# A change to a kernel

A Trainium2 kernel in Tile for eight cores. Each change is traced through the code before it is run; then its result is given, and at the end why.

## The inputs

From the reference program:

~~~python
kernel_name = 'mk_seq_postln_d1_jaxref_r4_756a73'
~~~

The reference program's inputs, by name, type and shape, before any split over the cores:

~~~text
L0_attn_batch: bfloat16 [16, 1024, 256]
L0_attn_W_qkv: bfloat16 [256, 768]
L0_attn_u_qkv: bfloat16 [768]
L0_attn_sigma_qkv: bfloat16 [1]
L0_attn_W_proj: bfloat16 [256, 256]
L0_attn_u_proj: bfloat16 [256]
L0_attn_sigma_proj: bfloat16 [1]
L0_ffn_weight_fp8: bfloat16 [256, 256]
L0_ffn_bias: bfloat16 [256]
L0_ffn_input_scale: bfloat16 [1]
L0_ffn_weight_scale: bfloat16 [1]
~~~

## The kernel

This version passes the check below. Parts that the changes do not touch are left out, as marked.

~~~python
import numpy as np
import concourse.bass as bass
from concourse.kernels.custom_comms.mesh import tile_mesh_allgather_device
from concourse import mybir
from concourse.libnrt import PhysicalAddress, get_dma_mask_from_physical, logical_to_physical_core_id
F32 = mybir.dt.float32
BF16 = mybir.dt.bfloat16
I32 = mybir.dt.int32
ALU = mybir.AluOpType
ACTF = mybir.ActivationFunctionType
P = 128
D = 256
HEADS = 16
SEQ = 1024
NB = 2
NT = SEQ // P
EPS = 1e-5
CHUNKS = [(0, 0, 4), (1, 0, 4), (0, 4, 4), (1, 4, 2), (1, 6, 1), (1, 7, 1)]
CAPS = (1, 2, 2)
PEW = "pe"
TAIL_PRI = {"last": 0, "guard": 1}
PELAT = 1.2
DVE_AHEAD = 0.9
def input_shard_spec():
    return {"L0_attn_batch": (("core_a", "core_b", "hbm"), None, None)}
def chunk_units(supers, qt0, nqt):
    stream = []
    for si, sup in enumerate(supers):
        pairs = [(g, a) for g, sh in sup for a in (4 * sh, 4 * sh + 2)]
        tails = []
        for g, a in pairs:
            for j in range(nqt):
                rest = [[("F", si, (g, a + e), qt0 + j, qt0 + q) for q in range(j + 1, nqt)] for e in range(2)]
                d = [("D", si, (g, a), qt0 + j)]
                stream += rest[0] + rest[1] + d if j == 1 and nqt == 4 else d + rest[0] + rest[1]
                tails.append(((g, a), qt0 + j))
        stream += [("T", si, tails[i:i + 2]) for i in range(0, len(tails), 2)]
        stream += [("F", si, (g, a + e), kt, qt0 + j) for g, a in pairs for e in range(2) for kt in range(qt0)
                   for j in range(nqt)]
    return [stream[c:c + 4] for c in range(0, len(stream), 4)]
def kernel(tc, ins, outs):
    nc = tc.nc
# ... lines 43 to 49 left out
    with contextlib.ExitStack() as st:
        cpool = st.enter_context(tc.tile_pool(name="const", bufs=1))
        work = st.enter_context(tc.tile_pool(name="work", bufs=2))
        ppool = st.enter_context(tc.tile_pool(name="pp", bufs=9))
        spsum = st.enter_context(tc.tile_pool(name="spsum", bufs=1, space=bass.MemoryType.PSUM))
        mpsum = st.enter_context(tc.tile_pool(name="mpsum", bufs=3, space=bass.MemoryType.PSUM))
        xs = cpool.tile([P, NB * NT, D], BF16, name="xs")
        ident = cpool.tile([P, P], BF16, name="ident")
        par = cpool.tile([P, 8], F32, name="par")
        wqkv = cpool.tile([P, 2, 3 * D], BF16, name="wqkv")
        uq = cpool.tile([1, 3 * D], BF16, name="uq")
        wp = cpool.tile([P, 2, D], BF16, name="wp")
        up = cpool.tile([P, D], BF16, name="up")
        wf = cpool.tile([P, 2, D], BF16, name="wf")
        bias = cpool.tile([P, D], BF16, name="bias")
        scal = cpool.tile([P, 4], BF16, name="scal")
# ... lines 66 to 76 left out
        zero = cpool.tile([P, 512], BF16, name="zero")
        nc.vector.memset(zero[:], 0.0)
        warm = cpool.tile([P, 1], F32, name="warm")
        nc.vector.memset(warm[:], 0.0)
        nc.scalar.activation(warm[:], warm[:], ACTF.Exp)
        ones = cpool.tile([P, P], F32, name="ones")
        nc.vector.memset(ones[:], 1.0)
        nc.sync.dma_start(out=xs[:, 8:12, :], in_=xsrc[:, 8:12, :])
        kA = cpool.tile([P, 4, 2, NB * SEQ], BF16, name="kA")
        kD = cpool.tile([P, 4, 2, NB * NT, 4, 64], BF16, name="kD")
        kAz = kA[:].rearrange("p a g t -> p (a g) t")
        kDz = kD[:].rearrange("p a g (n t) x w -> p (a g) n (t x w)", t=2)
        def clear_k(blk):
            nc.sync.dma_start(out=kAz[:, :, blk * 512:(blk + 1) * 512],
                              in_=zero[:].unsqueeze(1).to_broadcast([P, 8, 512]))
            for n in range(2):
                nc.sync.dma_start(out=kDz[:, :, 2 * blk + n, :], in_=zero[:].unsqueeze(1).to_broadcast([P, 8, 512]))
        def k_full(g, a, t):
            if a % 2 == 0:
                return kA[:, a // 2, g, t * P:(t + 1) * P]
            return kD[:, a // 2, g, t, 1:3, :].rearrange("p x w -> p (x w)")
        ones_b = cpool.tile([1, P], BF16, name="ones_b")
# ... lines 99 to 108 left out
        flags = cpool.tile([P, 8, 1], F32, name="flags")
        recs = cpool.tile([P, NB * NT * HEADS], F32, name="recs")
        rec_pos = [0]
        half = cpool.tile([P, 4], F32, name="half")
        nc.gpsimd.memset(half[:], 0.5)
        mhalf = cpool.tile([P, 4], F32, name="mhalf")
        nc.gpsimd.memset(mhalf[:], -0.5)
        xTs = {}
        def new_xT(blk):
            xTs[blk] = work.tile([P, 2, 512], BF16, tag="xT", name="xT")
        new_xT(0)
        qT = cpool.tile([P, 2, NB * SEQ], BF16, name="qT")
        v17 = cpool.tile([P, NB * NT, 2, 8, 17], BF16, name="v17")
        vlo = [cpool.tile([P, 4, 2, 8, 17], BF16, name=f"vlo{i}") for i in range(2)]
        vhi = [cpool.tile([P, 4, 2, 8, 17], BF16, name=f"vhi{i}") for i in range(2)]
# ... lines 124 to 127 left out
        tri = cpool.tile([P, 64], BF16, name="tri")
        nc.gpsimd.memset(tri[:], 1.0)
        for lo in (0, 64):
            nc.gpsimd.affine_select(out=tri[lo:lo + 64], in_=tri[lo:lo + 64], pattern=[[1, 64]], compare_op=ALU.is_ge,
                                    fill=0.0, base=0, channel_multiplier=-1)
        def split_v(blk):
            ts = slice(4 * blk, 4 * blk + 4)
            for dst, lo, o in ((vlo[blk // 2], 0, (0, 64)), (vhi[blk // 2], 64, (64, 0))):
                for r in range(2):
                    nc.sync.dma_start(out=dst[o[r]:o[r] + 64, :, r], in_=v17[lo:lo + 64, ts, r])
        osb = xs
        every = [nc.dram_tensor(f"every{ci}", [P, 7, c[2], D], BF16) for ci, c in enumerate(CHUNKS)]
        def sigma(w, u, ncols, nm, pool, tag, act):
            wu = cpool.tile([P, 2], F32, name=f"wu_{nm}")
            for c in (1, 0):
                junk = work.tile([P, 3 * D], BF16, tag="junk", name="junk", bufs=1)
# ... lines 144 to 146 left out
            wub = cpool.tile([P, 2], BF16, name=f"wub_{nm}")
# ... lines 148 to 150 left out
            ps = pool.tile([P, 512], F32, tag=tag, name="sig_ps")
# ... lines 152 to 156 left out
            sq = cpool.tile([P, 2], F32, name=f"sq_{nm}")
            rsb = cpool.tile([P, 8], F32, name=f"rsb_{nm}")
# ... lines 159 to 169 left out
            tot = pool.tile([P, 512], F32, tag=tag, name="sig_tot")
            nc.tensor.matmul(tot[:, 0:2], lhsT=ones[:], rhs=sq[:], start=True, stop=True)
            yield PEW
            r = cpool.tile([P, 1], F32, name=f"r_{nm}")
# ... lines 174 to 176 left out
            ratio = cpool.tile([P, 1], F32, name=f"ratio_{nm}")
# ... lines 178 to 181 left out
        def k_mm(blk, g, pool, tag):
            kp = pool.tile([P, 512], F32, tag=tag, name="k_ps")
            for h in range(2):
                nc.tensor.matmul(kp[:], lhsT=wqkv[:, h, D + g * P:D + (g + 1) * P], rhs=xTs[blk][:, h, :],
                                 start=(h == 0), stop=(h == 1))
            kf = work.tile([P, 512], BF16, tag="kf", name="kf")
            return kp, kf
        def k_mask(blk, g, kf, which):
            tok = slice(blk * 512, (blk + 1) * 512)
            ts = slice(blk * 4, blk * 4 + 4)
            for a in which:
                for o, i in k_dst(a, g, tok, ts, slice(0, P), kf):
                    nc.vector.tensor_scalar(o, i, par[:, a:a + 1], None, op0=ALU.mult)
        def k_dst(a, g, tok, ts, ps, kf):
            if a % 2 == 0:
                yield kD[ps, a // 2, g, ts, 0:4:3, :], kf[ps, :].rearrange("p (t x w) -> p t x w", x=2, w=64)
                yield kA[ps, a // 2, g, tok], kf[ps, :]
            else:
                yield kD[ps, a // 2, g, ts, 1:3, :].rearrange("p t x w -> p t (x w)"), kf[ps, :].rearrange("p (t w) -> p t w", w=P)
        def q_mm(blk, g, pool, tag):
            qp = pool.tile([P, 512], F32, tag=tag, name="q_ps")
            for h in range(2):
                nc.tensor.matmul(qp[:], lhsT=wqkv[:, h, g * P:(g + 1) * P], rhs=xTs[blk][:, h, :],
                                 start=(h == 0), stop=(h == 1))
            return qp
        def q_ev(blk, g, qp):
            tok = slice(blk * 512, (blk + 1) * 512)
            nc.vector.tensor_scalar(qT[:, g, tok], qp[:], qsc[:], None, op0=ALU.mult)
        def v_part(blk, tt, pool, tag, act):
            t0 = blk * 4
            vp = pool.tile([P, 2, D], F32, tag=tag, name="v_ps")
            for t in range(2):
                a = (tt * 2 + t) * P
                for h in range(2):
                    nc.tensor.matmul(vp[:, t, :], lhsT=xTs[blk][:, h, a:a + P], rhs=wqkv[:, h, 2 * D:3 * D],
                                     start=(h == 0), stop=(h == 1))
            yield PEW
            vv = vp[:].rearrange("p t (i r e) -> p t r i e", r=2, e=16)
            for t in range(2):
                nc.vector.tensor_copy(v17[:, t0 + tt * 2 + t, :, :, 0:16], vv[:, t])
            if tt == 1:
                split_v(blk)
            yield (2.0 if blk == 3 else -1.0), 0.7, True
        hooks = {}
        def mask_gen(blk, g, kf):
            for a in range(0, 8, 2):
                k_mask(blk, g, kf, (a, a + 1))
                yield 0, 0.8
        def kq_gen(blk, g):
            kp, kf = k_mm(blk, g, mpsum, "m")
            yield PEW
            nc.vector.tensor_copy(kf[:], kp[:])
            if blk in (1, 3):
                tok = slice(blk * 512, (blk + 1) * 512)
                for a in range(8):
                    for o, i in k_dst(a, g, tok, slice(blk * 4, blk * 4 + 4), slice(16 * a, 16 * a + 16), kf):
                        if len(i.shape) == 4:
                            for y_ in range(2):
                                nc.sync.dma_start(out=o[:, :, y_, :], in_=i[:, :, y_, :])
                        else:
                            nc.sync.dma_start(out=o, in_=i)
            else:
                hooks["spawn"](f"mask{blk}_{g}", mask_gen(blk, g, kf))
            yield (2.0 if blk == 3 else -1.0), 0.66, True
            qp = q_mm(blk, g, mpsum, "m")
            yield PEW
            q_ev(blk, g, qp)
            yield (2.0 if blk == 3 else -1.0), 0.66, True
        def qkv_gen(blk):
            t0 = blk * 4
            new_xT(blk)
            tp = mpsum.tile([P, 2, 512], BF16, tag="m", name="xt_ps")
            for h in range(2):
                for t in range(4):
                    nc.tensor.transpose(tp[:, h, t * P:(t + 1) * P], xs[:, t0 + t, h * P:(h + 1) * P], ident[:])
            yield PEW
            for h in range(2):
                nc.vector.tensor_copy(xTs[blk][:, h, :], tp[:, h, :])
            yield 0.2, 1.2, True
            for g in range(2):
                yield from kq_gen(blk, g)
        def v_gen(blk):
            for tt in range(2):
                yield from v_part(blk, tt, mpsum, "m", False)
        M_ALL = {mybir.EngineType.PE, mybir.EngineType.Activation, mybir.EngineType.DVE, mybir.EngineType.SP}
        order = st.enter_context(tc.manual_schedule(engines=M_ALL))
        ub = spsum.tile([P, 2, 512], F32, tag="s2", name="ub")
        ub = ub[:].rearrange("p c w -> p (c w)")
        wps = mpsum.tile([P, 512], F32, tag="m", name="wps")
        ub = ub[:, 0:3 * D]
        def keep_warm(ps, n, cols):
            for _ in range(n):
                nc.tensor.matmul(ps[:, 0:cols], lhsT=zero[:, 0:P], rhs=zero[:, 0:cols], start=True, stop=True,
                                 skip_group_check=True)
# ... lines 276 to 280 left out
        xt_a = spsum.tile([P, 2, 512], F32, tag="s1", name="xt_a")
        xt_b = spsum.tile([P, 1, 512], F32, tag="s0", name="xt_b")
        sg = sigma(wqkv, ub, 3 * D, "qkv", mpsum, "m", True)
        q0 = cpool.tile([P, 512], BF16, name="q0")
        sig2 = cpool.tile([P, 1], F32, name="sig2")
        qsc = cpool.tile([P, 1], F32, name="qsc")
# ... lines 287 to 307 left out
        def start_rest():
            nc.vector.tensor_scalar(qT[:, 0, 0:512], q0[:], qsc[:], None, op0=ALU.mult)
            k_mask(0, 0, kf0, (4, 5, 6, 7))
        def rest0():
            yield from kq_gen(0, 1)
        s12 = cpool.tile([P, 1], F32, name="s12")
        sc_f = cpool.tile([P, 4], F32, name="sc_f")
        inv_is = cpool.tile([P, 1], F32, name="inv_is")
        eps2 = cpool.tile([P, 1], F32, name="eps2")
        is2 = cpool.tile([P, 1], F32, name="is2")
        eis2 = cpool.tile([P, 1], F32, name="eis2")
        tail = [False]
        bias_z = cpool.tile([P, D], F32, name="bias_z")
        wfT = cpool.tile([P, 2, D], BF16, name="wfT")
        fsc = sc_f[:, 3:4]
        def prep():
            yield from sigma(wp, up[:], D, "proj", mpsum, "m", False)
            nc.vector.tensor_copy(sc_f[:], scal[:])
            r12 = cpool.tile([P, 1], F32, name="r12")
            root = cpool.tile([P, 1], F32, name="root12")
            nc.vector.tensor_tensor(r12[:], rat["qkv"][:], rat["proj"][:], op=ALU.mult)
            nc.gpsimd.tensor_tensor(root[:], r12[:], half[:, 0:1], op=ALU.pow)
            yield 1.8, 0.3
            nc.vector.scalar_tensor_tensor(out=s12[:], in0=root[:], scalar=sc_f[:, 0:1], in1=sc_f[:, 1:2], op0=ALU.mult, op1=ALU.mult)
            ais = cpool.tile([P, 1], F32, name="ais")
            nc.vector.scalar_tensor_tensor(out=ais[:], in0=sc_f[:, 2:3], scalar=-1.0, in1=sc_f[:, 2:3], op0=ALU.mult, op1=ALU.max)
            nc.vector.reciprocal(inv_is[:], ais[:])
            nc.vector.tensor_tensor(is2[:], ais[:], ais[:], op=ALU.mult)
            nc.vector.tensor_scalar(eis2[:], is2[:], EPS, None, op0=ALU.mult)
            nc.vector.scalar_tensor_tensor(out=eps2[:], in0=inv_is[:], scalar=EPS, in1=inv_is[:], op0=ALU.mult, op1=ALU.mult)
            nc.vector.tensor_scalar(bias_z[:], bias[:], inv_is[:], None, op0=ALU.mult)
            yield 0.2, 1.0, True
            wft_ps = mpsum.tile([P, 2, D], BF16, tag="m", name="wft_ps")
            for i in range(2):
                for o in range(2):
                    nc.tensor.transpose(wft_ps[:, i, o * P:(o + 1) * P], wf[:, o, i * P:(i + 1) * P], ident[:])
            yield PEW
            nc.vector.tensor_copy(wfT[:], wft_ps[:])
            yield 0.2, 0.4
        class Chunk:
            pass
        def make_chunk(ci, b, qt0, nqt):
            ch = Chunk()
            ch.ci, ch.b, ch.qt0, ch.nqt = ci, b, qt0, nqt
            ch.attn = work.tile([P, 4, D], BF16, tag="attn", name="attn", bufs=4)
            hgs = [(0, 0), (0, 1), (1, 0), (1, 1)]
            per = {1: 2, 2: 2, 3: 2, 4: 1}[nqt]
            ch.supers = [hgs[i:i + per] for i in range(0, 4, per)]
            ch.units = []
            ch.avt = {}
            ch.left = {}
            ch.units = chunk_units(ch.supers, qt0, nqt)
            for u in ch.units:
                for blk in u:
                    ch.left[blk[1]] = ch.left.get(blk[1], 0) + 1
            return ch
# ... lines 364 to 367 left out
        def emit_qk(G):
            ch = G.ch
            G.s_ps = spsum.tile([P, G.cap, 512], F32, tag="s%d" % G.slot, name="s_ps")
            def qcols(g, c0, n):
                return q0[:, c0:c0 + n] if G.raw else qT[:, g, c0:c0 + n]
            for i, u in enumerate(G.us):
                segs = []
                for c, blk in enumerate(u):
                    if blk[0] == "F":
                        _, _, (g, a), kt, qt = blk
                        key = (g, a, kt)
                        if segs and segs[-1][0] == key and segs[-1][1] + segs[-1][2] == qt:
                            segs[-1][2] += 1
                        else:
                            segs.append([key, qt, 1, c])
                    else:
                        segs.append([blk, None, None, c])
                for key, qlo, nq, c in segs:
                    o = G.s_ps[:, i, c * P:]
                    if qlo is not None:
                        g, a, kt = key
                        nc.tensor.matmul(o[:, 0:nq * P], lhsT=k_full(g, a, ch.b * NT + kt),
                                         rhs=qcols(g, ch.b * SEQ + qlo * P, nq * P), start=True, stop=True)
                    elif key[0] == "D":
                        _, _, (g, a), t = key
                        tok = ch.b * SEQ + t * P
                        lhsT = kD[:, a // 2, g, ch.b * NT + t, 0:2, :].rearrange("p x w -> p (x w)")
                        nc.tensor.matmul(o[:, 0:P], lhsT=lhsT, rhs=qcols(g, tok, P), start=True, stop=True)
                    else:
                        for x, ((g, a), t) in enumerate(key[2]):
                            tok = ch.b * SEQ + t * P + 64
                            lhsT = kD[:, a // 2, g, ch.b * NT + t, 2:4, :].rearrange("p x w -> p (x w)")
                            nc.tensor.matmul(o[:, 64 * x:64 * x + 64], lhsT=lhsT, rhs=qcols(g, tok, 64),
                                             start=True, stop=True)
        def emit_exp(G):
            n = len(G.us)
            p_sb = ppool.tile([P, 2, 512], BF16, tag="p", name="p_sb")
# ... lines 405 to 422 left out
        def emit_av(G):
            ch = G.ch
            nqt, qt0, b = ch.nqt, ch.qt0, ch.b
            evs = []
            for i, u in enumerate(G.us):
                for c, blk in enumerate(u):
                    si = blk[1]
                    first = si not in ch.avt
                    if first:
                        ch.avt[si] = mpsum.tile([P, nqt, len(ch.supers[si]), 4, 17], F32, tag="m", name="av_ps")
                    av = ch.avt[si]
                    ch.left[si] -= 1
                    last = ch.left[si] == 0
                    p_blk = G.p_sb[:, i, c * P:(c + 1) * P]
                    if blk[0] == "F":
                        _, _, (g, a), kt, qt = blk
                        gi = ch.supers[si].index((g, a // 4))
                        nc.tensor.matmul(av[:, qt - qt0, gi, a % 4, :], lhsT=p_blk,
                                         rhs=v17[:, b * NT + kt, a % 2, 4 * g + a // 2, :],
                                         start=first, stop=last, skip_group_check=True)
                    elif blk[0] == "D":
                        _, _, (g, a), t = blk
                        gi = ch.supers[si].index((g, a // 4))
                        nc.tensor.matmul(av[:, t - qt0, gi, a % 4:a % 4 + 2, :], lhsT=p_blk,
                                         rhs=vlo[b][:, t % 4, :, 4 * g + a // 2, :],
                                         start=first, stop=last, skip_group_check=True)
                    else:
                        for x, ((g, a), t) in enumerate(blk[2]):
                            gi = ch.supers[si].index((g, a // 4))
                            nc.tensor.matmul(av[64:128, t - qt0, gi, a % 4:a % 4 + 2, :],
                                             lhsT=p_blk[:, 64 * x:64 * x + 64],
                                             rhs=vhi[b][:, t % 4, :, 4 * g + a // 2, :],
                                             start=False, stop=last and x == len(blk[2]) - 1, skip_group_check=True)
                    if last:
                        evs.append((ch, si, av))
            return evs
        def evacuate(ch, si, av):
            nqt = ch.nqt
            attn_v = ch.attn[:].rearrange("p t (g s x e) -> p t g s x e", g=2, s=2, x=4)
# ... lines 462 to 481 left out
        def post(ci, b, qt0, nqt, attn, exch=True):
            t0 = b * NT + qt0
            aT_ps = mpsum.tile([P, 2, 512], BF16, tag="m", name="aT_ps")
# ... lines 485 to 487 left out
            aT = work.tile([P, 2, 256], BF16, tag="aT", name="aT", bufs=4)
            yield PEW
            nc.vector.tensor_copy(aT[:, :, :nqt * P], aT_ps[:, :, :nqt * P])
            yield 0.2, 0.07 + 0.13 * nqt, True
            y = work.tile([P, 2, D], F32, tag="y", name="y", bufs=4)
            mv = work.tile([P, 4, 2], F32, tag="mv", name="mv", bufs=4)
            rstd = work.tile([P, 4], F32, tag="rstd", name="rstd", bufs=4)
            x1 = y
            def norm_stats(src, extra):
                bss = []
                for t in range(nqt):
                    bs = work.tile([P, 6], F32, tag="bs", name="bs", bufs=8)
                    nc.vector.bn_stats(out=bs[:], in_=src[:, t, :])
                    bss.append(bs)
                    yield 0, 0.335
                for t in range(nqt):
                    nc.vector.bn_aggr(out=mv[:, t, :], in_=bss[t][:])
                if tail[0]:
                    if extra:
                        nc.scalar.activation(rstd[:, :nqt], mv[:, :nqt, 1], ACTF.Sqrt, bias=eis2[:], scale=is2[:])
                    else:
                        nc.scalar.activation(rstd[:, :nqt], mv[:, :nqt, 1], ACTF.Sqrt, bias=eps2[:])
                    yield 0.5, 0.1
                    nc.vector.reciprocal(rstd[:, :nqt], rstd[:, :nqt])
                    return
                if extra:
                    nc.vector.tensor_scalar(rstd[:, :nqt], mv[:, :nqt, 1], EPS, is2[:], op0=ALU.add, op1=ALU.mult)
                else:
                    nc.vector.tensor_scalar(rstd[:, :nqt], mv[:, :nqt, 1], eps2[:], None, op0=ALU.add)
                nc.gpsimd.tensor_tensor(rstd[:, :nqt], rstd[:, :nqt], mhalf[:, :nqt], op=ALU.pow)
                yield 1.8, 0.45
            for tt in range(0, nqt, 2):
                n = min(2, nqt - tt)
                pj = mpsum.tile([P, 2, D], F32, tag="m", name="pj")
# ... lines 522 to 526 left out
                nc.vector.scalar_tensor_tensor(
                    out=y[:, tt:tt + n, :], in0=pj[:, :n, :], scalar=s12[:], in1=xs[:, t0 + tt:t0 + tt + n, :],
                    op0=ALU.mult, op1=ALU.add)
                yield 0, 0.13 + 0.27 * n
            yield from norm_stats(y, True)
            xq = work.tile([P, 2, D], BF16, tag="xq", name="xq", bufs=4)
            pairs = [slice(t, min(t + 2, nqt)) for t in range(0, nqt, 2)]
            mags = [work.tile([P, 2, D], F32, tag="mag", name="mag") for _ in pairs]
            rqs = [work.tile([P, 2, D], F32, tag="rq", name="rq") for _ in pairs]
# ... lines 536 to 561 left out
            qT_ps = mpsum.tile([P, 2, 512], BF16, tag="m", name="qT_ps")
            for h in range(2):
                for t in range(nqt):
                    nc.tensor.transpose(qT_ps[:, h, t * P:(t + 1) * P], xq[:, t, h * P:(h + 1) * P], ident[:])
            xqT = work.tile([P, 2, 256], BF16, tag="xqT", name="xqT", bufs=4)
            yield PEW
            nc.vector.tensor_scalar(xqT[:, :, :nqt * P], qT_ps[:, :, :nqt * P], 448.0, -448.0, op0=ALU.min, op1=ALU.max)
            yield 0.2, 0.07 + 0.13 * nqt, True
            for tt in range(0, nqt, 2):
                n = min(2, nqt - tt)
                fp = mpsum.tile([P, 2, D], F32, tag="m", name="fp")
# ... lines 573 to 588 left out
        with tc.collective(replica_groups=[list(range(8))], shared_outs=[e[:] for e in every] + [flags[:]], sems=len(CHUNKS) + 1) as cc:
            def exchange(ci, b, qt0, nqt):
                t0 = b * NT + qt0
                sl = slice(t0, t0 + nqt)
                for arm in tc.SwitchCoreId([mybir.EngineType.Pool, mybir.EngineType.SP], n=128):
# ... lines 594 to 599 left out
                    else:
                        cc.wait_entry_barrier(synchronizes=[every[ci][:]])
                        total = sum(bin(get_dma_mask_from_physical(
                            logical_to_physical_core_id(base + r, arm.node_id_4), root.phys)).count("1") for r in range(1, 8))
                        cc.wait_inc(cc.sems[ci], total, acquire=[every[ci][:]])
                        nc.sync.dma_start(out=outv[0, b, :, qt0:qt0 + nqt, :], in_=osb[:, sl, :])
                        for t in range(nqt):
# ... lines 607 to 611 left out
            now = [0.0]
            def add(name, gen, pe=True):
                ent = Ent()
                ent.gen, ent.name, ent.ready, ent.pe, ent.wait = gen, name, now[0], pe, False
                fill.append(ent)
                names[name] = ent
            def spawn(name, gen):
                add(name, gen, False)
                fill.insert(0, fill.pop())
            hooks["spawn"] = spawn
            after = {"rest0": "", "mask0": "", "mask2": "", "qkv2": "rest0", "v2": "qkv2", "qkv1": "v2", "v1": "qkv1", "prep": "v2", "qkv3": "v1", "v3": "qkv3"}
            dve = [0.0]
            evict = [0.0]
            pes = [0.0]
            def step(ent):
                try:
                    y_ = next(ent.gen)
                except StopIteration:
                    fill.remove(ent)
                    names.pop(ent.name, None)
                    dve[0] = max(dve[0], now[0]) + 0.4
                    return
                if y_ is PEW:
                    ent.wait, ent.pe, ent.ready = True, False, now[0] + (0.65 if tail[0] else PELAT)
                else:
                    dve[0] = max(dve[0], now[0]) + y_[1]
                    if ent.wait:
                        evict[0] = dve[0]
                    ent.wait = False
                    ent.ready = dve[0] + y_[0]
                    ent.pe = len(y_) > 2 and y_[2]
            def run_fill(room):
                while True:
                    busy = any(e.wait for e in fill) + len(evacs) + (evict[0] > now[0] + 0.3)
                    for ent in sorted(fill, key=lambda e: not e.wait):
                        if after.get(ent.name.split("_")[0], "prep") in names:
                            continue
                        if ent.pe:
                            if busy <= room and pes[0] >= 1 and ent.ready <= now[0] + 0.4:
                                pes[0] = 0
                                step(ent)
                                break
                        elif ent.ready <= max(now[0], dve[0]) and dve[0] < now[0] + DVE_AHEAD:
                            step(ent)
                            break
                    else:
                        return
            def drain(name):
                while name in names:
                    step(names[name])
                for nm in [n for n in names if n.startswith("mask")]:
                    while nm in names:
                        step(names[nm])
            seq = []
            for ci, (b, qt0, nqt) in enumerate(CHUNKS):
                chunks[ci] = ch = make_chunk(ci, b, qt0, nqt)
                for u in ch.units:
                    if seq and seq[-1].ch is ch and len(seq[-1].us) < seq[-1].cap:
                        seq[-1].us.append(u)
                    else:
                        G = Grp()
# ... lines 673 to 676 left out
            for G in seq:
                G.starts = any((G.ch.ci, blk[1]) != last_si for u in G.us for blk in u)
                last_si = (G.ch.ci, G.us[-1][-1][1])
            need = {1: "qkv2", 2: "qkv1", 3: "qkv3"}
            def qk(i):
                if i >= len(seq):
                    return
                G = seq[i]
                if G is not seq[0] and G.ch is not seq[i - 1].ch and G.ch.ci in need:
                    drain(need[G.ch.ci])
                if G.ch.ci == 0 and any(blk[1] > 1 for u in G.us for blk in u):
                    drain("rest0")
                emit_qk(G)
            add("rest0", rest0())
            add("qkv2", qkv_gen(2))
            add("v2", v_gen(2))
            add("prep", prep(), False)
            add("qkv1", qkv_gen(1))
            add("v1", v_gen(1))
            add("qkv3", qkv_gen(3))
            add("v3", v_gen(3))
            AHEAD, LAG = 3, 3
            nbad = cpool.tile([P, 2], F32, name="nbad")
            mine = cpool.tile([P, 1], F32, name="mine")
            nrec = NB * NT * HEADS
            nlast = CHUNKS[-1][2] * HEADS
            def guard_early():
                for i, lo, hi in ((0, 0, nrec - nlast),):
                    lim = work.tile([P, 256], F32, tag="lim", name="lim", bufs=1)
                    nc.vector.tensor_scalar(lim[:, lo:hi], recs[:, lo:hi], 1e-20, 1e20, op0=ALU.max, op1=ALU.min)
                    yield 0, 0.1
                    nc.vector.scalar_tensor_tensor(out=lim[:, lo:hi], in0=lim[:, lo:hi], scalar=1.0, in1=recs[:, lo:hi],
                                                   op0=ALU.mult, op1=ALU.not_equal, accum_out=nbad[:, i:i + 1])
                    yield 0, 0.1
            evacs = []
            def av_step(j):
                if seq[j].ch.ci in need:
                    drain(need[seq[j].ch.ci].replace("qk", ""))
                for ev in emit_av(seq[j]):
                    evacs.append([now[0] + 0.9, ev, None])
                pch = seq[j].ch
                if j + 1 < len(seq) and seq[j + 1].ch is not pch:
                    evacs[-1][2] = (pch, seq[j + 1].ch is seq[-1].ch)
            def flush(all_=False):
                while evacs and (all_ or evacs[0][0] <= now[0]):
                    _, ev, done = evacs.pop(0)
                    dve[0] = max(dve[0], now[0]) + evacuate(*ev)
                    if done:
                        pch, near_end = done
                        for o in range(0, pch.nqt, 2):
                            gen = post(pch.ci, pch.b, pch.qt0 + o, min(2, pch.nqt - o), pch.attn[:, o:, :], o + 2 >= pch.nqt)
                            add(f"post{pch.ci}_{o}", gen)
                            fill[-1].ready = dve[0] + 0.2
                        if near_end:
                            add("guard0", guard_early(), False)
# ... lines 732 to 738 left out
            for i, G in enumerate(seq):
# ... lines 740 to 742 left out
                if i in (1, 2):
                    for _ in v_part(0, i - 1, mpsum, "m", False):
                        pass
                    if i == 2:
                        clear_k(1)
                        clear_k(3)
                flush()
                while i >= 6 and avp <= i - (LAG if seq[avp].diag or seq[avp].ch.ci < 3 else 1):
                    av_step(avp)
                    avp += 1
                if i >= len(seq) - 2:
                    if i == len(seq) - 2:
                        tail_ps = spsum.tile([P, seq[i - 1].cap, 512], F32, tag="s%d" % seq[i - 1].slot, name="tail_ps")
                    keep_warm(tail_ps[:, 0, :], 4, 256)
                if i > 1:
                    pes[0] += len(G.us) / (1.5 if "qkv1" in names else 2.5)
                    nxt = seq[avp:avp + 2]
                    run_fill(1 if not any(g.starts for g in nxt) else 0)
            for j in range(avp, len(seq)):
                av_step(j)
            flush(True)
            tail[0] = True
            def guard():
                for i, lo, hi in ((1, nrec - nlast, nrec),):
                    lim = work.tile([P, 256], F32, tag="lim", name="lim", bufs=1)
# ... lines 768 to 772 left out
                fps = mpsum.tile([P, 512], F32, tag="m", name="flag_ps")
# ... lines 774 to 777 left out
                cc.remote_dma_broadcast_einops(flags[:], mine[:], remote_sem=cc.sems[len(CHUNKS)], repeat="R p f -> S p R f")
                cc.wait_inc(cc.sems[len(CHUNKS)], 16, acquire=[flags[:]])
                yield 0, 0.1
            nc.scalar.activation(warm[:], ones[:, 0:1], ACTF.Sqrt)
# ... lines 782 to 787 left out
            while fill:
                order_ = sorted(fill, key=lambda e: TAIL_PRI.get(e.name, 2))
                ent = next((e for e in order_ if e.ready <= dve[0]), None)
                if ent is not order_[0] and ent is not None and not ent.pe and order_[0].ready < dve[0] + 0.2:
                    ent = None
                if ent is None:
                    dve[0] = min(e.ready for e in order_ if e.ready > dve[0])
# ... lines 795 to 801 left out
            fsum = cpool.tile([P, 1], F32, name="fsum")
            flag = cpool.tile([P, 1], I32, name="flag")
            nc.vector.tensor_reduce(fsum[:], flags[:, :, 0], axis=mybir.AxisListType.X, op=ALU.add)
            nc.vector.tensor_scalar(flag[:], fsum[:], 0.0, 1.0, op0=ALU.add, op1=ALU.min)
        def careful():
            tail[0] = False
            nc.sync.dma_start(out=xs[:], in_=xsrc[:, :, :])
            neg = cpool.tile([P, P], F32, name="neg")
# ... lines 810 to 812 left out
            for b in range(NB):
                for qt0 in (0, 4):
                    attn = work.tile([P, 4, D], BF16, tag="attn", name="attn", bufs=4)
                    for j in range(4):
# ... lines 817 to 819 left out
                        for h in range(HEADS):
                            g, a = h // 8, h % 8
                            sp = spsum.tile([P, 2, 512], F32, tag="s1", name="sp")
# ... lines 823 to 832 left out
                            mx = work.tile([P, 1], F32, tag="mx", name="mx")
                            nc.vector.tensor_reduce(mx[:], sf[:, 0:n], axis=mybir.AxisListType.X, op=ALU.max)
                            nc.vector.tensor_scalar(mx[:], mx[:], -1.0, None, op0=ALU.mult)
                            pr = ppool.tile([P, 2, 512], BF16, tag="p", name="pr")
                            pf = pr[:].rearrange("p c w -> p (c w)")
                            nc.scalar.activation(pf[:, 0:n], sf[:, 0:n], ACTF.Exp, bias=mx[:])
                            pt = spsum.tile([P, 8, P], BF16, tag="s0", name="pt")
                            for k in range(qt + 1):
                                nc.tensor.transpose(pt[:, k, :], pf[:, k * P:(k + 1) * P], ident[:])
                            pts = ppool.tile([P, 8, P], BF16, tag="p", name="pts")
                            nc.vector.tensor_copy(pts[:, 0:qt + 1, :], pt[:, 0:qt + 1, :])
                            ov = mpsum.tile([P, 512], F32, tag="m", name="ov")
# ... lines 845 to 847 left out
                            rc = work.tile([P, 1], F32, tag="rc", name="rc")
# ... lines 849 to 854 left out
        with tc.If(bad > 0):
            careful()
            all_o = nc.dram_tensor("all_o", [8, P, NB * NT, D], BF16)
            my_o = nc.dram_tensor("my_o", [P, NB * NT, D], BF16)
# ... lines 859 to 864 left out
~~~

## The check

Each version is built for the chip and then run in the instruction-level simulator with its race detector on. The run must end, and the outputs must be finite and agree with the reference within bounds. A version can fail by a data race, a semaphore race, a deadlock, NaN or inf, wrong values, a read of memory that it has not written, or a refusal by the build. The simulator fills memory that was never written with NaN and refuses most reads of bytes that still belong to an earlier tile. Tile gives a tile its slot at its first write; tiles of one tag take their slots in the order in which the code first writes them, while other ready work may be reordered; a deadlock over slots is found when the kernel is built.

## Change 1, to the kernel above

~~~diff
--- before.py
+++ after.py
@@ -15,7 +15,7 @@
 NB = 2
 NT = SEQ // P
 EPS = 1e-5
-CHUNKS = [(0, 0, 4), (1, 0, 4), (0, 4, 4), (1, 4, 2), (1, 6, 1), (1, 7, 1)]
+CHUNKS = [(0, 0, 4), (0, 4, 4), (1, 0, 4), (1, 4, 2), (1, 6, 1), (1, 7, 1)]
 CAPS = (1, 2, 2)
 PEW = "pe"
 TAIL_PRI = {"last": 0, "guard": 1}
@@ -27,16 +27,16 @@
     stream = []
     for si, sup in enumerate(supers):
         pairs = [(g, a) for g, sh in sup for a in (4 * sh, 4 * sh + 2)]
+        stream += [("F", si, (g, a + e), kt, qt0 + j) for g, a in pairs for e in range(2) for kt in range(qt0)
+                   for j in range(nqt)]
         tails = []
         for g, a in pairs:
             for j in range(nqt):
-                rest = [[("F", si, (g, a + e), qt0 + j, qt0 + q) for q in range(j + 1, nqt)] for e in range(2)]
+                rest = [("F", si, (g, a + e), qt0 + j, qt0 + q) for e in range(2) for q in range(j + 1, nqt)]
                 d = [("D", si, (g, a), qt0 + j)]
-                stream += rest[0] + rest[1] + d if j == 1 and nqt == 4 else d + rest[0] + rest[1]
+                stream += rest + d if j == 1 and nqt == 4 else d + rest
                 tails.append(((g, a), qt0 + j))
         stream += [("T", si, tails[i:i + 2]) for i in range(0, len(tails), 2)]
-        stream += [("F", si, (g, a + e), kt, qt0 + j) for g, a in pairs for e in range(2) for kt in range(qt0)
-                   for j in range(nqt)]
     return [stream[c:c + 4] for c in range(0, len(stream), 4)]
 def kernel(tc, ins, outs):
     nc = tc.nc
@@ -132,8 +132,11 @@
                                     fill=0.0, base=0, channel_multiplier=-1)
         def split_v(blk):
             ts = slice(4 * blk, 4 * blk + 4)
-            for dst, lo, o in ((vlo[blk // 2], 0, (0, 64)), (vhi[blk // 2], 64, (64, 0))):
+            for dst, lo, o in ((vlo[blk % 2], 0, (0, 64)), (vhi[blk % 2], 64, (64, 0))):
                 for r in range(2):
+                    if blk == 0 and o[r] == lo:
+                        nc.vector.tensor_copy(dst[lo:lo + 64, :, r], v17[lo:lo + 64, ts, r])
+                        continue
                     nc.sync.dma_start(out=dst[o[r]:o[r] + 64, :, r], in_=v17[lo:lo + 64, ts, r])
         osb = xs
         every = [nc.dram_tensor(f"every{ci}", [P, 7, c[2], D], BF16) for ci, c in enumerate(CHUNKS)]
@@ -221,17 +224,19 @@
                 nc.vector.tensor_copy(v17[:, t0 + tt * 2 + t, :, :, 0:16], vv[:, t])
             if tt == 1:
                 split_v(blk)
-            yield (2.0 if blk == 3 else -1.0), 0.7, True
+                if blk < 2:
+                    clear_k(blk + 2)
+            yield (2.0 if blk > 1 else -1.0), 0.7, True
         hooks = {}
         def mask_gen(blk, g, kf):
             for a in range(0, 8, 2):
                 k_mask(blk, g, kf, (a, a + 1))
                 yield 0, 0.8
-        def kq_gen(blk, g):
+        def k_gen(blk, g):
             kp, kf = k_mm(blk, g, mpsum, "m")
             yield PEW
             nc.vector.tensor_copy(kf[:], kp[:])
-            if blk in (1, 3):
+            if blk > 1:
                 tok = slice(blk * 512, (blk + 1) * 512)
                 for a in range(8):
                     for o, i in k_dst(a, g, tok, slice(blk * 4, blk * 4 + 4), slice(16 * a, 16 * a + 16), kf):
@@ -242,12 +247,13 @@
                             nc.sync.dma_start(out=o, in_=i)
             else:
                 hooks["spawn"](f"mask{blk}_{g}", mask_gen(blk, g, kf))
-            yield (2.0 if blk == 3 else -1.0), 0.66, True
+            yield (2.0 if blk > 1 else -1.0), 0.66, True
+        def q_part(blk, g):
             qp = q_mm(blk, g, mpsum, "m")
             yield PEW
             q_ev(blk, g, qp)
-            yield (2.0 if blk == 3 else -1.0), 0.66, True
-        def qkv_gen(blk):
+            yield (2.0 if blk > 1 else -1.0), 0.66, True
+        def q_gen(blk):
             t0 = blk * 4
             new_xT(blk)
             tp = mpsum.tile([P, 2, 512], BF16, tag="m", name="xt_ps")
@@ -259,7 +265,7 @@
                 nc.vector.tensor_copy(xTs[blk][:, h, :], tp[:, h, :])
             yield 0.2, 1.2, True
             for g in range(2):
-                yield from kq_gen(blk, g)
+                yield from q_part(blk, g)
         def v_gen(blk):
             for tt in range(2):
                 yield from v_part(blk, tt, mpsum, "m", False)
@@ -309,7 +315,8 @@
             nc.vector.tensor_scalar(qT[:, 0, 0:512], q0[:], qsc[:], None, op0=ALU.mult)
             k_mask(0, 0, kf0, (4, 5, 6, 7))
         def rest0():
-            yield from kq_gen(0, 1)
+            yield from k_gen(0, 1)
+            yield from q_part(0, 1)
         s12 = cpool.tile([P, 1], F32, name="s12")
         sc_f = cpool.tile([P, 4], F32, name="sc_f")
         inv_is = cpool.tile([P, 1], F32, name="inv_is")
@@ -444,14 +451,14 @@
                         _, _, (g, a), t = blk
                         gi = ch.supers[si].index((g, a // 4))
                         nc.tensor.matmul(av[:, t - qt0, gi, a % 4:a % 4 + 2, :], lhsT=p_blk,
-                                         rhs=vlo[b][:, t % 4, :, 4 * g + a // 2, :],
+                                         rhs=vlo[t // 4][:, t % 4, :, 4 * g + a // 2, :],
                                          start=first, stop=last, skip_group_check=True)
                     else:
                         for x, ((g, a), t) in enumerate(blk[2]):
                             gi = ch.supers[si].index((g, a // 4))
                             nc.tensor.matmul(av[64:128, t - qt0, gi, a % 4:a % 4 + 2, :],
                                              lhsT=p_blk[:, 64 * x:64 * x + 64],
-                                             rhs=vhi[b][:, t % 4, :, 4 * g + a // 2, :],
+                                             rhs=vhi[t // 4][:, t % 4, :, 4 * g + a // 2, :],
                                              start=False, stop=last and x == len(blk[2]) - 1, skip_group_check=True)
                     if last:
                         evs.append((ch, si, av))
@@ -485,11 +492,11 @@
             for h in range(2):
                 for t in range(nqt):
                     nc.tensor.transpose(aT_ps[:, h, t * P:(t + 1) * P], attn[:, t, h * P:(h + 1) * P], ident[:])
-            aT = work.tile([P, 2, 256], BF16, tag="aT", name="aT", bufs=4)
+            aT = work.tile([P, 2, 256], BF16, tag="aT", name="aT", bufs=3)
             yield PEW
             nc.vector.tensor_copy(aT[:, :, :nqt * P], aT_ps[:, :, :nqt * P])
             yield 0.2, 0.07 + 0.13 * nqt, True
-            y = work.tile([P, 2, D], F32, tag="y", name="y", bufs=4)
+            y = work.tile([P, 2, D], F32, tag="y", name="y", bufs=3)
             mv = work.tile([P, 4, 2], F32, tag="mv", name="mv", bufs=4)
             rstd = work.tile([P, 4], F32, tag="rstd", name="rstd", bufs=4)
             x1 = y
@@ -529,10 +536,10 @@
                     op0=ALU.mult, op1=ALU.add)
                 yield 0, 0.13 + 0.27 * n
             yield from norm_stats(y, True)
-            xq = work.tile([P, 2, D], BF16, tag="xq", name="xq", bufs=4)
+            xq = work.tile([P, 2, D], BF16, tag="xq", name="xq", bufs=3)
             pairs = [slice(t, min(t + 2, nqt)) for t in range(0, nqt, 2)]
-            mags = [work.tile([P, 2, D], F32, tag="mag", name="mag") for _ in pairs]
-            rqs = [work.tile([P, 2, D], F32, tag="rq", name="rq") for _ in pairs]
+            mags = [work.tile([P, 2, D], F32, tag="mag", name="mag", bufs=3) for _ in pairs]
+            rqs = [work.tile([P, 2, D], F32, tag="rq", name="rq", bufs=3) for _ in pairs]
             for t in range(nqt):
                 nc.vector.tensor_scalar(x1[:, t, :], y[:, t, :], mv[:, t, 0:1], rstd[:, t:t + 1],
                                         op0=ALU.subtract, op1=ALU.mult)
@@ -563,7 +570,7 @@
             for h in range(2):
                 for t in range(nqt):
                     nc.tensor.transpose(qT_ps[:, h, t * P:(t + 1) * P], xq[:, t, h * P:(h + 1) * P], ident[:])
-            xqT = work.tile([P, 2, 256], BF16, tag="xqT", name="xqT", bufs=4)
+            xqT = work.tile([P, 2, 256], BF16, tag="xqT", name="xqT", bufs=3)
             yield PEW
             nc.vector.tensor_scalar(xqT[:, :, :nqt * P], qT_ps[:, :, :nqt * P], 448.0, -448.0, op0=ALU.min, op1=ALU.max)
             yield 0.2, 0.07 + 0.13 * nqt, True
@@ -619,11 +626,22 @@
                 add(name, gen, False)
                 fill.insert(0, fill.pop())
             hooks["spawn"] = spawn
-            after = {"rest0": "", "mask0": "", "mask2": "", "qkv2": "rest0", "v2": "qkv2", "qkv1": "v2", "v1": "qkv1", "prep": "v2", "qkv3": "v1", "v3": "qkv3"}
+            chain = ["rest0", "q1", "k1_0", "v1", "k1_1", "prep", "q2", "k2_0", "k2_1", "v2", "q3", "k3_0", "k3_1", "v3"]
+            def blocked(name):
+                if name.startswith("mask"):
+                    return False
+                if name in chain:
+                    return any(n in names for n in chain[:chain.index(name)])
+                if name in started or name == "guard0":
+                    return False
+                return "prep" in names or sum(n in names for n in started) > 1
+            started = set()
             dve = [0.0]
             evict = [0.0]
             pes = [0.0]
             def step(ent):
+                if ent.name.startswith("post"):
+                    started.add(ent.name)
                 try:
                     y_ = next(ent.gen)
                 except StopIteration:
@@ -644,7 +662,7 @@
                 while True:
                     busy = any(e.wait for e in fill) + len(evacs) + (evict[0] > now[0] + 0.3)
                     for ent in sorted(fill, key=lambda e: not e.wait):
-                        if after.get(ent.name.split("_")[0], "prep") in names:
+                        if blocked(ent.name):
                             continue
                         if ent.pe:
                             if busy <= room and pes[0] >= 1 and ent.ready <= now[0] + 0.4:
@@ -657,11 +675,38 @@
                     else:
                         return
             def drain(name):
+                if name in chain:
+                    if name not in names:
+                        return
+                    for n in chain[:chain.index(name)]:
+                        while n in names:
+                            step(names[n])
                 while name in names:
                     step(names[name])
                 for nm in [n for n in names if n.startswith("mask")]:
                     while nm in names:
                         step(names[nm])
+            def blk_of(ch, t):
+                return 2 * ch.b + t // 4
+            def drain_qk(G):
+                for u in G.us:
+                    for blk in u:
+                        if blk[0] == "T":
+                            (g, a), t = blk[2][0]
+                            kt = qt = t
+                        else:
+                            g, kt, qt = blk[2][0], blk[3], blk[-1]
+                        if G.ch.ci == 0:
+                            if g == 1:
+                                drain("rest0")
+                        else:
+                            drain("q%d" % blk_of(G.ch, qt))
+                            drain("k%d_%d" % (blk_of(G.ch, kt), g))
+            def drain_av(G):
+                for u in G.us:
+                    for blk in u:
+                        t = blk[2][0][1] if blk[0] == "T" else blk[3]
+                        drain("v%d" % blk_of(G.ch, t))
             seq = []
             for ci, (b, qt0, nqt) in enumerate(CHUNKS):
                 chunks[ci] = ch = make_chunk(ci, b, qt0, nqt)
@@ -677,24 +722,18 @@
             for G in seq:
                 G.starts = any((G.ch.ci, blk[1]) != last_si for u in G.us for blk in u)
                 last_si = (G.ch.ci, G.us[-1][-1][1])
-            need = {1: "qkv2", 2: "qkv1", 3: "qkv3"}
             def qk(i):
-                if i >= len(seq):
-                    return
-                G = seq[i]
-                if G is not seq[0] and G.ch is not seq[i - 1].ch and G.ch.ci in need:
-                    drain(need[G.ch.ci])
-                if G.ch.ci == 0 and any(blk[1] > 1 for u in G.us for blk in u):
-                    drain("rest0")
-                emit_qk(G)
+                if i < len(seq):
+                    drain_qk(seq[i])
+                    emit_qk(seq[i])
             add("rest0", rest0())
-            add("qkv2", qkv_gen(2))
-            add("v2", v_gen(2))
+            for blk in (1, 2, 3):
+                add(f"q{blk}", q_gen(blk))
+                for g in range(2):
+                    add(f"k{blk}_{g}", k_gen(blk, g))
+                add(f"v{blk}", v_gen(blk))
             add("prep", prep(), False)
-            add("qkv1", qkv_gen(1))
-            add("v1", v_gen(1))
-            add("qkv3", qkv_gen(3))
-            add("v3", v_gen(3))
+            fill.sort(key=lambda e: chain.index(e.name))
             AHEAD, LAG = 3, 3
             nbad = cpool.tile([P, 2], F32, name="nbad")
             mine = cpool.tile([P, 1], F32, name="mine")
@@ -710,8 +749,7 @@
                     yield 0, 0.1
             evacs = []
             def av_step(j):
-                if seq[j].ch.ci in need:
-                    drain(need[seq[j].ch.ci].replace("qk", ""))
+                drain_av(seq[j])
                 for ev in emit_av(seq[j]):
                     evacs.append([now[0] + 0.9, ev, None])
                 pch = seq[j].ch
@@ -743,9 +781,6 @@
                 if i in (1, 2):
                     for _ in v_part(0, i - 1, mpsum, "m", False):
                         pass
-                    if i == 2:
-                        clear_k(1)
-                        clear_k(3)
                 flush()
                 while i >= 6 and avp <= i - (LAG if seq[avp].diag or seq[avp].ch.ci < 3 else 1):
                     av_step(avp)
@@ -755,7 +790,7 @@
                         tail_ps = spsum.tile([P, seq[i - 1].cap, 512], F32, tag="s%d" % seq[i - 1].slot, name="tail_ps")
                     keep_warm(tail_ps[:, 0, :], 4, 256)
                 if i > 1:
-                    pes[0] += len(G.us) / (1.5 if "qkv1" in names else 2.5)
+                    pes[0] += len(G.us) / (1.5 if "k1_1" in names else 2.5)
                     nxt = seq[avp:avp + 2]
                     run_fill(1 if not any(g.starts for g in nxt) else 0)
             for j in range(avp, len(seq)):
@@ -787,6 +822,7 @@
             idle = [1, 5, 1]
             while fill:
                 order_ = sorted(fill, key=lambda e: TAIL_PRI.get(e.name, 2))
+                order_ = [e for e in order_ if TAIL_PRI.get(e.name, 2) < 2 or not blocked(e.name)]
                 ent = next((e for e in order_ if e.ready <= dve[0]), None)
                 if ent is not order_[0] and ent is not None and not ent.pe and order_[0].ready < dve[0] + 0.2:
                     ent = None
~~~

### Trace

1. The diff in order.
 - `CHUNKS`: batch 0's second half moves to position 1. `every{ci}` and the exchange follow `ci`.
 - `chunk_units`: off-diagonal F blocks now precede the D/F/T blocks. `rest` is flattened.
 - `split_v`: buffers `vlo`/`vhi` are chosen by `blk % 2`. Two of block 0's four copies become VectorE copies.
 - `v_part`: calls `clear_k(blk + 2)`. Blocks above 1 get the 2.0 delay.
 - `kq_gen` splits into `k_gen` and `q_part`; `qkv_gen` becomes `q_gen`. Blocks 2 and 3 use DMA masks, blocks 0 and 1 VectorE masks.
 - `emit_av`: reads `vlo[t // 4]`, `vhi[t // 4]`.
 - `post`: `aT`, `y`, `xq`, `xqT` go from 4 to 3 slots, `mag`, `rq` from 2 to 3.
 - Scheduler: `chain`, `blocked`, `started`, a new `drain`, `drain_qk`, `drain_av`. The `clear_k` calls at `i == 2` go, and the tail loop filters by `blocked`.

2. Does the buffer parity match its reader? Block is 2b + t//4, with t in 0..7, so blk % 2 = t//4. Block 2 (b=1, t=0..3) is written to `vlo[0]` and read as `vlo[0]`; block 3 uses `vlo[1]`. The destination partitions and r do not depend on blk, so the zero halves stay untouched. Indices agree.

3. Is `vlo[0]` overwritten by block 2 before chunk 0 has read it in program order? Chunk 0 has 4 supers of 32 + 4 = 36 blocks, that is 36 units, about 22 groups. Its last AV is issued near i = 25. `v2` sits behind `q1`, `k1_0`, `v1`, `k1_1`, `prep`, `q2`, `k2_0`, `k2_1`; about twenty PE steps, at most roughly one per group and each waiting on an eviction. That lies far beyond i = 25. For `vlo[1]`, chunk 1 has 4 × (64 + 36) / 4 = 100 units, about 60 groups, ending near i = 85. `v3` needs at least twelve more PE steps after `v2`, at the slower `/ 2.5` allowance. A forced `v3` comes only from chunk 3's `drain_av`, after every AV of chunk 1. Tile's WAR tracking then orders the DMA. Closed by distance rather than by an explicit guard.

4. VectorE copies in `split_v(0)`: `vlo` has lo=0, o[0]=0; `vhi` has lo=64, o[0]=64. Both have source and destination on the same partitions, shapes [64,4,8,17]. r=1 keeps the DMA that shifts partitions. Legal.

5. Are zeros present before the partial writes of K? `k_gen` writes 16-partition slices for blocks 2 and 3. `clear_k(2)` is emitted at `v_part(0, 1)`, which is at i = 2; `clear_k(3)` in `v1`. `k2_0` and `k3_0` come after `v1` in `chain`, so the clears precede. Blocks 0 and 1 get all 128 partitions from `k_mask`: even a fill `kA` and x = 0 and 3 of `kD`, odd a fill x = 1 and 2. Covered without a clear.

6. Does the new `drain` leave masks pending? `if name not in names: return` skips the mask loop when, say, `k1_0` is gone but `mask1_0` is not. Followed: chunk 1's diagonal starts at unit 36 + 16 = 52, near group 31, emitted near i = 28. Before that, every F block with kt < 4 calls `drain("k0_0")`, and "k0_0" is not in `chain`, so it falls through and empties all masks. `drain_av` with "v0" does the same for chunk 0 and for chunk 1's F blocks. Only a mask spawned in the last fill before a diagonal group, with `k1_0` also removed there, could escape. Removal costs another PE allotment, and the spawned mask stands first in `fill`. Super 0 needs only a = 0..3. The window is at most very narrow.

7. `drain_qk` indices: D gives kt = qt = t through `blk[3]` and `blk[-1]`; F gives kt, qt; T takes its first tail, whose partner has the same g and block. Chunk 0 needs only "rest0" for g = 1. Right.

8. PSUM accumulation with F first: the Trainium skill on PSUM says that `first_mm` clears the bits of the whole bank on the quadrants written. The first F writes 128 partitions, so all four quadrants clear. Later F and D have start False and overwrite or add by bit. T writes 64:128 after the D of the same columns. `last` now falls on T, which carries `stop=last and x == ...`. Holds.

9. Unit alignment: 64 F per super in chunks 1 and 3 keeps D at a unit start. Chunk 4 has 48 + 6 = 54 per super, giving DDDD, TTFF, and later FFDD, DDTT. Chunk 5 has 56 + 6. `emit_exp` is partly left out, so its treatment is not judged; mixed units of these kinds existed in the old stream, where super 1 began at offset 54.

10. `xT` has 2 slots: `q2` reuses block 0's, `q3` block 1's. The strict chain puts `k1_1` and `v1` before `q2`, and `v2` before `q3`. `kf` has 2 slots: `k2_0` needs `mask1_0` or `mask1_1` fully issued; `prep` and `q2` stand between, and the mask drains of step 6 too. No cycle seen.

11. Post slots: at most 2 started posts pass `blocked`, and "last" in the tail bypasses it, giving 3 live sets against 3 slots. A fourth live set would be needed for a cycle over these slots. `attn` has 4 slots for 6 chunks: chunk 4's evacuation needs chunk 0's transposes, which `blocked` lets start once `prep` has left; `prep` leaves at the latest at chunk 2's `drain("q2")`, and the posts themselves are not forced there. Space: minus 1+2+1+1 KiB, plus 2+2 KiB, so it shrinks.

12. Can a forced drain meet three full "m" slots? An open AV plus two waiting posts would block the drained matmul on PE, with the freeing VectorE operations issued later. Before `prep` ends no post runs, so the drains of `rest0`, `q1`, `k1_0`, `v1` meet one AV and perhaps one pending evacuation. Later, chain entries precede posts in `fill` and estimates put `q2` and `k2` ahead of need; `q3`, `k3`, `v3` are closer. `run_fill(0)` near a new super also limits waiting posts. Not shown to occur, not excluded.

13. Tail loop: a post is blocked only while two started ones are in `names`, and those are unblocked, so `order_` is not empty. `fill.sort` sees only names of `chain`.

14. Weighing: no printed line gives a certain failure. The riskiest new access is the reuse of `vlo[0]` by block 2, closed by `chain` order. The remaining doubts are a PSUM slot cycle in a late drain, found at build, and the narrow mask window. A pass is the likelier forecast.

Verdict before the run: it passes the check (chance of passing: 69 in 100).

### Result

The version passed the check.

## Why change 1 passed

A near version deadlocked:

~~~text
concourse.bass_interp.DeadlockException: Deadlock detected!
Tile y_3208 (needed by I-3224, InstTensorScalarPtr from kernel.py::534) is waiting for a slot of tag 'y' (without tag= or offset=, a tile's tag is its name) of pool 'work' (bufs=4); all of that tag's slots are held by y_2407, y_2768, y_2930, y_2970.
If the tiles on a line above must be live at the same time, raise bufs= for their tag or give some of them another tag.
Core 0, ins I-3244, InstTensorScalarPtr from kernel.py::591 deadlocked waiting for instruction I-3224, InstTensorScalarPtr from kernel.py::534 to start in instruction I-3244
[cut]
~~~

From that version to this one (the hunks that bear on the fault; 2 others are left out):

~~~diff
--- before.py
+++ after.py
@@ -493,9 +493,9 @@
                 for t in range(nqt):
                     nc.tensor.transpose(aT_ps[:, h, t * P:(t + 1) * P], attn[:, t, h * P:(h + 1) * P], ident[:])
-            aT = work.tile([P, 2, 256], BF16, tag="aT", name="aT", bufs=4)
+            aT = work.tile([P, 2, 256], BF16, tag="aT", name="aT", bufs=3)
             yield PEW
             nc.vector.tensor_copy(aT[:, :, :nqt * P], aT_ps[:, :, :nqt * P])
             yield 0.2, 0.07 + 0.13 * nqt, True
-            y = work.tile([P, 2, D], F32, tag="y", name="y", bufs=4)
+            y = work.tile([P, 2, D], F32, tag="y", name="y", bufs=3)
             mv = work.tile([P, 4, 2], F32, tag="mv", name="mv", bufs=4)
             rstd = work.tile([P, 4], F32, tag="rstd", name="rstd", bufs=4)
@@ -633,9 +633,14 @@
                 if name in chain:
                     return any(n in names for n in chain[:chain.index(name)])
-                return "prep" in names
+                if name in started or name == "guard0":
+                    return False
+                return "prep" in names or sum(n in names for n in started) > 1
+            started = set()
             dve = [0.0]
             evict = [0.0]
             pes = [0.0]
             def step(ent):
+                if ent.name.startswith("post"):
+                    started.add(ent.name)
                 try:
                     y_ = next(ent.gen)
@@ -818,4 +823,5 @@
             while fill:
                 order_ = sorted(fill, key=lambda e: TAIL_PRI.get(e.name, 2))
+                order_ = [e for e in order_ if TAIL_PRI.get(e.name, 2) < 2 or not blocked(e.name)]
                 ent = next((e for e in order_ if e.ready <= dve[0]), None)
                 if ent is not order_[0] and ent is not None and not ent.pe and order_[0].ready < dve[0] + 0.2:
~~~

The near version breaks on how many `post` generators are open at once. Each first writes its `y` at the `scalar_tensor_tensor` into `y[:, tt:tt + n, :]`, and keeps it through the normalisation.

The near version's `blocked` ended in `return "prep" in names`, so once `prep` was gone any number of posts could start. Its message shows four `y` tiles held, `y_2407`, `y_2768`, `y_2930` and `y_2970`, and a fifth, `y_3208`, wanted by I-3224. I-3244 then waits for I-3224 to start. VectorE is under `manual_schedule`, so its order is as written. The message puts I-3244 at line 591. The `scalar_tensor_tensor` that stands at line 527 of the kernel above is its line 534, so 591 falls in the left-out lines after `fp`, where `post` ends. I-3244 is thus late work of a post, likely one of those that hold a slot.

The passing version returns `"prep" in names or sum(n in names for n in started) > 1`, with `started` filled in `step`, so a third post cannot begin while two are open. The added filter on `order_` applies this in the tail too. There an entry with `TAIL_PRI` below 2 bypasses the cap, which could make three, and `y` has `bufs=3`. The cap decides, not the slot count: `y` went down from 4 to 3. The rule, that a tile waits until a slot of its tag is free, is the message's. A pass here settles nothing about the chip.

The trace in hindsight. The forecast was right. Step 11 decided it: at most two started posts, plus "last", against three slots.

Step 3 is false in "at least twelve more PE steps after `v2`". Up to the `split_v` of block 3 the printed generators give 7 steps that issue matmuls: three in `q3`, one each in `k3_0` and `k3_1`, two in `v3`. With the PE-gated steps on which `q3`, `k3_0` and `k3_1` end, it is 10. The margin before block 3 overwrites `vlo[1]` is thus smaller than claimed, and no printed guard holds it; in this run the values came out right.

The result settles, for this schedule, step 12's doubt about `mpsum` slots and step 6's mask window. Steps 9 and 3 leaned on left-out lines (`emit_exp`, the advance of `now`). Step 7 did not note that `drain("rest0")` also returns early, the same window as step 6.

To carry over. When a hand-ordered scheduler opens generators that each hold a pool slot across many steps, count how many can be open at once in both the main loop and the tail, including entries that bypass the cap, and compare that with `bufs`.
